# A change to a kernel

A Trainium2 kernel in Tile. Each change is traced through the code before it is run; then its result is given, and at the end why.

## The inputs

From the reference program:

~~~python
kernel_name = 'mk_prb_d1_jaxref_r2_1632b0'
~~~

The reference program's inputs, by name, type and shape:

~~~text
L0_attn_x: float32 [8, 1024, 512]
L0_attn_wq: float32 [512, 16, 32]
L0_attn_wk: float32 [512, 16, 32]
L0_attn_wv: float32 [512, 16, 32]
L0_attn_wo: float32 [512, 512]
L0_attn_omega: float32 [128, 32]
L0_attn_ln1_g: float32 [512]
L0_attn_ln1_b: float32 [512]
L0_attn_w1: float32 [512, 2048]
L0_attn_b1: float32 [2048]
L0_attn_w2: float32 [2048, 512]
L0_attn_b2: float32 [512]
L0_attn_ln2_g: float32 [512]
L0_attn_ln2_b: float32 [512]
L0_ffn_W_r: float32 [512, 512]
L0_ffn_W_k: float32 [512, 512]
L0_ffn_W_v: float32 [512, 512]
L0_ffn_mu_r: float32 [512]
L0_ffn_mu_k: float32 [512]
~~~

## The kernel

This version passes the check below.

~~~python
import math
from contextlib import ExitStack
from itertools import islice
import concourse.bass as bass
import concourse.tile as tile
from concourse import mybir
from concourse._compat import with_exitstack
F32 = mybir.dt.float32
F16 = mybir.dt.float16
I32 = mybir.dt.int32
AF = mybir.ActivationFunctionType
ALU = mybir.AluOpType
AX = mybir.AxisListType
PSUM = bass.MemoryType.PSUM
DRAM = bass.MemoryType.DRAM
NB, S, D = 8, 1024, 512
H, HK, M = 16, 32, 128
FF = 2048
NG = 4
BLK = 512
XO = 16
NBK = NB * S // BLK
SX = 4.0
SW = 256.0
SV = 16.0
SU = 16.0
SG = 16.0
SKA = 4.0
KSC = 32.0 ** -0.25
EPSP = 0.375
LNA = math.log(EPSP / (1e-6 * 128.0 ** 0.5))
SKV = 2.0 ** -2 / (2.0 ** 15 * SV)
L11 = 2.0 ** 11
KMODE = 'addd'
QMODE = ['ap', 'ap', 'ap', 'ap']
EQ_BUFS = 3
PQ_BUFS = 4
EARLY = {
    "v", "skk", "ekh", "ekl", "kvp0", "kvp1", "kvp2", "kvp3", "kvt", "kvr", "xt", "mxk", "bik", "nsq",
}
LOW = {"xb", "mhk", "mlk", "mhr", "mlr", "kh", "kl", "rsg", "xs", "df", "xm", "kr"}
FD0 = 56
FDEF = 6
CSLOT = 3
LASTF = 10
U2_BUFS = 5
WPOOL = {"v": 4, "k": 4, "q": 1, "fr": 0}
WSLOT = {1: ("v", "fk"), 3: ("fr", "k", "q"), 4: ("fv",), 8: ("o",)}
W2A = 8
CL = 6
CE = 10
WBM = 1
PREORD = [(0, 0), (0, 1), (0, 2), (0, 3), (1, 0), (1, 1), (1, 2), (1, 3)]
LANES = {
    "mlp": (0, 0.054, 9, 9, 0),
    "L": (0.184, 0.07),
    "big": (0.08, 0.117),
    "QB": (0.111, 0.254),
    "KB": (0, 0.173),
    "KC": (0.04, 0.117),
    "QD": (0.228, 0.057),
    "QE": (0.739, 0.19),
    "ns": (0.85, 0.1),
    "pl": (0.357, 0.01),
    "mix": (0.264, 0.155),
}
@with_exitstack
def block_kernel(ctx, tc, x, wq, wk, wv, wo, om3, ln1_g, ln1_b, w1, b1, w2, b2,
                 ln2_g, ln2_b, wr, wkk, wvv, mu_r, mu_k, out):
    nc = tc.nc
    dram = ctx.enter_context(tc.tile_pool(name="dram", bufs=1, space=DRAM))
    xn_d = [dram.tile([128, D], F32, name=f"xnd{i}") for i in range(NB * 8)]
    at_d = [dram.tile([128, D], F32, name=f"atd{i}") for i in range(NB * 8)]
    ff_d = [dram.tile([128, D], F32, name=f"ffd{i}") for i in range(NB * 8)]
    def split_w(pool, dst_h, dst_l, src, on_pool):
        st = pool.tile([128, 512], F32, name="wst", tag="e", bufs=4)
        nc.sync.dma_start(out=st, in_=src)
        nc.scalar.activation(dst_h, st, AF.Copy, scale=SW)
        if on_pool:
            nc.scalar.activation(st, st, AF.Copy, scale=SW)
            nc.gpsimd.tensor_tensor(dst_l, st, dst_h, ALU.subtract)
        else:
            nc.vector.scalar_tensor_tensor(dst_l, st, SW, dst_h, ALU.mult, ALU.subtract)
    def ln_stats(pool, ts, eps, tag, scale=1.0, bufs=2):
        n = len(ts)
        def sm(shape, nm, dt=F32):
            return pool.tile(shape, dt, name=nm + tag, tag=nm + tag, bufs=bufs)
        mv = sm([128, n, 2], "mv")
        for i, t in enumerate(ts):
            st = pool.tile([128, 6], F32, name="bst" + tag, tag="bst" + tag, bufs=bufs)
            nc.vector.bn_stats(st, t)
            nc.vector.bn_aggr(mv[:, i, :], st)
        v = sm([128, n], "va")
        nc.vector.tensor_scalar(v, mv[:, :, 1], eps, None, ALU.add)
        y = sm([128, n], "rs")
        yi = y.bitcast(I32)
        nc.vector.tensor_scalar(yi, v.bitcast(I32), 1, None, ALU.logical_shift_right)
        nc.vector.tensor_scalar(yi, yi, -1, 0x5F3759DF, ALU.mult, ALU.add)
        w = sm([128, n], "nw")
        for f in (1.0, 1.0, scale):
            nc.vector.tensor_tensor(w, v, y, ALU.mult)
            nc.vector.tensor_tensor(w, w, y, ALU.mult)
            nc.vector.tensor_scalar(w, w, -0.5 * f, 1.5 * f, ALU.mult, ALU.add)
            nc.vector.tensor_tensor(y, y, w, ALU.mult)
        return [(mv[:, i, 0:1], y[:, i:i + 1]) for i in range(n)]
    bctx = ExitStack()
    pmm = ctx.enter_context(tc.tile_pool(name="pmm", bufs=2, space=PSUM))
    mem = {"n": 0}
    def mmt(shape, name):
        mem["n"] += 1
        if "px" in mem and mem["n"] % 3 == 0:
            return mem["px"].tile(shape, F32, name=name, tag="mm")
        return pmm.tile(shape, F32, name=name, tag="mm")
    def mm3(ps, stat, mov, sel_s, sel_m):
        n = 0
        for c in range(4):
            for a, w in ((0, 0), (0, 1), (1, 0)):
                nc.tensor.matmul(
                    ps, sel_s(stat[a], c), sel_m(mov[w], c), start=(n == 0), stop=(n == 11)
                )
                n += 1
    def mlp_stage():
        lp = bctx.enter_context(tc.tile_pool(name="rB", bufs=1, side="right"))
        rp = []
        w1h = lp.tile([128, 16, 4, 128], F16, name="w1h")
        w1l = lp.tile([128, 16, 4, 128], F16, name="w1l")
        w2t = {}
        npiece = [0]
        def stl(shape, dt, name, bufs=2):
            return lp.tile(shape, dt, name=name, tag=name, bufs=bufs)
        def st(shape, dt, name, bufs=2):
            return rp[0].tile(shape, dt, name=name, tag=name, bufs=bufs)
        def split(dst_h, dst_l, src, view=lambda t: t):
            stg = stl([128, 512], F32, "stg", 3)
            nc.sync.dma_start(out=stg, in_=src)
            stg = view(stg)
            npiece[0] += 1
            if npiece[0] % WBM:
                nc.gpsimd.tensor_scalar(dst_h, stg, SW, None, ALU.mult)
            else:
                nc.scalar.activation(dst_h, stg, AF.Copy, scale=SW)
            nc.vector.scalar_tensor_tensor(dst_l, stg, SW, dst_h, ALU.mult, ALU.subtract)
        def load_w1(q):
            qs = slice(q * 4, q * 4 + 4)
            for c in range(4):
                split(
                    w1h[:, qs, c, :], w1l[:, qs, c, :],
                    w1[c * 128:(c + 1) * 128, q * 512:(q + 1) * 512],
                    lambda t: t.rearrange("p (f k) -> p f k", f=4),
                )
        def load_w2(fc):
            if fc == 0:
                w2t[0] = rp[0].tile([128, 16, 512], F16, name="w2h")
                w2t[1] = rp[0].tile([128, 16, 512], F16, name="w2l")
            split(w2t[0][:, fc, :], w2t[1][:, fc, :], w2[fc * 128:(fc + 1) * 128, :])
        def bvec(pool, src, name):
            t = pool.tile([128, D], F32, name=name, tag=name, bufs=1)
            nc.sync.dma_start(out=t, in_=src[None, :].to_broadcast([128, D]))
            return t
        gb = []
        x1T = {}
        x1b = {}
        x1s = {}
        def pre(n, t):
            if t == 0:
                x1b[n] = (st if n % 2 else stl)([128, 2, 4, BLK], F16, "x1b", 1)
                x1T[n] = (x1b[n][:, 0], x1b[n][:, 1])
                ts = []
                if n == 0:
                    gb.extend((bvec(lp, ln1_g, "g1"), bvec(lp, ln1_b, "be1")))
                for k in range(4):
                    s = (st if n % 2 else stl)([128, 512], F32, "x1", 4)
                    nc.sync.dma_start(out=s, in_=at_d[n * 4 + k])
                    xn = stl([128, 512], F32, "stg", 3)
                    nc.sync.dma_start(out=xn, in_=xn_d[n * 4 + k])
                    nc.vector.scalar_tensor_tensor(s, xn, 1.0 / SX, s, ALU.mult, ALU.add)
                    ts.append(s)
                x1s[n] = list(zip(ts, ln_stats(lp, ts, 1e-6, "P", bufs=2)))
            tt = slice(t * 128, (t + 1) * 128)
            x1, (mean, rs) = x1s[n][t]
            if n:
                nc.vector.tensor_scalar(x1, x1, mean, rs, ALU.subtract, ALU.mult)
                nc.gpsimd.tensor_tensor(x1, x1, gb[0], ALU.mult)
                nc.gpsimd.tensor_tensor(x1, x1, gb[1], ALU.add)
            else:
                nc.vector.scalar_tensor_tensor(x1, x1, mean, gb[0], ALU.subtract, ALU.mult)
                nc.vector.scalar_tensor_tensor(x1, x1, rs, gb[1], ALU.mult, ALU.add)
            hl = stl([128, 2, D], F16, "hl", 2)
            nc.scalar.activation(hl[:, 0, :], x1, AF.Copy, scale=SX)
            nc.vector.scalar_tensor_tensor(hl[:, 1, :], x1, SX, hl[:, 0, :], ALU.mult, ALU.subtract)
            nc.sync.dma_start(
                out=x1b[n][:, :, :, tt], in_=hl.rearrange("p z (c k) -> p (z c) k", c=4), transpose=True
            )
            if n:
                nc.gpsimd.tensor_tensor(x1, x1, bb2, ALU.add)
        gel = {}
        accs = {}
        def mlp1(n, fc):
            if "pw" in mem and fc % 2:
                ps = mem["pw"].tile([128, BLK], F32, name="psw1", tag="w1")
            else:
                ps = mmt([128, BLK], "psw0")
            mm3(ps, (w1h, w1l), x1T[n], lambda a, c: a[:, fc, c, :], lambda a, c: a[:, c, :])
            g = stl([128, BLK], F32, "g", 2)
            nc.scalar.activation(g, ps, AF.Gelu, scale=1.0 / (SX * SW), bias=b1t[:, fc:fc + 1])
            if n == NBK - 1 and fc >= LASTF:
                gg = mem["sp"].tile([128, 2, BLK], F16, name="gg", tag="oT", bufs=6)
                gh, gl = gg[:, 0], gg[:, 1]
            else:
                gh = st([128, BLK], F16, "gh", 2)
                gl = st([128, BLK], F16, "gl", 2)
            nc.vector.tensor_scalar(gh, g, SG, None, ALU.mult)
            nc.vector.scalar_tensor_tensor(gl, g, SG, gh, ALU.mult, ALU.subtract)
            gel[n, fc] = (gh, gl)
        def mlp2(n, fc, ts=range(4)):
            gh, gl = gel[n, fc]
            for t in ts:
                if fc == 0:
                    accs[n, t] = pacc.tile([128, 512], F32, name="acc", tag="acc")
                a = accs[n, t]
                tt = slice(t * 128, (t + 1) * 128)
                nc.tensor.matmul(a, gh[:, tt], w2t[0][:, fc, :], start=(fc == 0), stop=False)
                nc.tensor.matmul(a, gh[:, tt], w2t[1][:, fc, :], start=False, stop=False)
                nc.tensor.matmul(a, gl[:, tt], w2t[0][:, fc, :], start=False, stop=(fc == 15))
        def fin(n, tt=range(4)):
            ys = [x1s[n][t][0] for t in tt]
            xs = []
            for t in tt:
                i = n * 4 + t
                f = stl([128, 512], F32, "stg", 3)
                nc.sync.dma_start(out=f, in_=ff_d[i])
                xi = st([128, 512], F32, "xi", 2)
                nc.sync.dma_start(out=xi, in_=x[i * 128:(i + 1) * 128, :])
                nc.gpsimd.tensor_tensor(xi, xi, be2, ALU.add)
                nc.vector.scalar_tensor_tensor(xi, f, 0.5 / (SKA * SW), xi, ALU.mult, ALU.add)
                xs.append(xi)
            for t, y in zip(tt, ys):
                nc.vector.scalar_tensor_tensor(y, accs[n, t], 1.0 / (SG * SW), y, ALU.mult, ALU.add)
            for t, y, xi, (mean, rs) in zip(tt, ys, xs, ln_stats(rp[0], ys, 1e-6, "F", bufs=2)):
                i = n * 4 + t
                nc.vector.scalar_tensor_tensor(y, y, mean, g2, ALU.subtract, ALU.mult)
                nc.vector.scalar_tensor_tensor(y, y, rs, xi, ALU.mult, ALU.add)
                nc.sync.dma_start(out=out[i * 128:(i + 1) * 128, :], in_=y)
        b1t = lp.tile([128, 16], F32, name="b1t")
        nc.sync.dma_start(out=b1t, in_=b1)
        for f, t in PREORD:
            (load_w1(t) if f else pre(0, t))
            yield
        mem["low"].close()
        rp.append(bctx.enter_context(tc.tile_pool(name="lB", bufs=1)))
        bb2 = bvec(rp[0], b2, "bb2")
        mem["tail"]()
        pacc = bctx.enter_context(tc.tile_pool(name="pacc", bufs=4, space=PSUM, side="right", reuse_waits="tile"))
        for fc in range(W2A):
            load_w2(fc)
        for n in range(NBK):
            for fc in range(17):
                if n == 0 and fc + W2A < 16:
                    load_w2(fc + W2A)
                if fc < 16:
                    mlp1(n, fc)
                if fc >= 1 and (n < NBK - 1 or fc <= LASTF):
                    mlp2(n, fc - 1)
                if 6 <= fc < 10 and n + 1 < NBK:
                    pre(n + 1, fc - 6)
                yield
            if n == 0:
                for t in range(4):
                    x1 = x1s[0][t][0]
                    nc.gpsimd.tensor_tensor(x1, x1, bb2, ALU.add)
                g2 = bvec(rp[0], ln2_g, "g2")
                be2 = bvec(rp[0], ln2_b, "be2")
            if n < NBK - 1:
                fin(n)
                yield
        for t in range(4):
            for fc in range(LASTF, 16):
                mlp2(n, fc, (t,))
            fin(n, (t,))
    with ExitStack() as actx:
        early = ExitStack()
        low = ExitStack()
        proj = ExitStack()
        wp = ctx.enter_context(tc.tile_pool(name="wA", bufs=1))
        sp = ctx.enter_context(tc.tile_pool(name="spA", bufs=2))
        wL = low.enter_context(tc.tile_pool(name="wL", bufs=1))
        spL = low.enter_context(tc.tile_pool(name="spL", bufs=2))
        wE = early.enter_context(tc.tile_pool(name="wE", bufs=1, side="right"))
        spE = early.enter_context(tc.tile_pool(name="spE", bufs=2, side="right"))
        pac = proj.enter_context(tc.tile_pool(name="pac", bufs=2, space=PSUM))
        ppj = proj.enter_context(tc.tile_pool(name="ppj", bufs=3, space=PSUM, side="right"))
        def st(shape, dt, name, bufs=2):
            pool = spE if name in EARLY else spL if name in LOW else sp
            return pool.tile(shape, dt, name=name, tag=name, bufs=bufs)
        mem["px"] = proj.enter_context(tc.tile_pool(name="pmx", bufs=1, space=PSUM))
        P = {"pj": (ppj, "pj"), "ac": (pac, "ac")}
        def pst(shape, name, k):
            return P[k][0].tile(shape, F32, name=name, tag=P[k][1])
        ones16 = wp.tile([128, 128], F16)
        nc.gpsimd.memset(ones16, 1.0)
        oms = wp.tile([96, 128], F16)
        mur = wp.tile([128, 4], F32)
        muk = wp.tile([128, 4], F32)
        def consts():
            o3 = sp.tile([96, 128], F32, tag="e", bufs=4, name="o3")
            nc.sync.dma_start(out=o3, in_=om3)
            omf = sp.tile([96, 128], F16, tag="e", bufs=4, name="omf")
            nc.scalar.activation(omf, o3, AF.Copy, scale=SU)
            oml = sp.tile([96, 128], F16, tag="e", bufs=4, name="oml")
            nc.vector.scalar_tensor_tensor(oml, o3, SU, omf, ALU.mult, ALU.subtract)
            nc.vector.tensor_copy(oms[0:64, :], omf[0:64, :])
            nc.vector.tensor_copy(oms[64:96, :], oml[64:96, :])
            nc.sync.dma_start(out=mur, in_=mu_r)
            nc.sync.dma_start(out=muk, in_=mu_k)
        W = {}
        WSRC = {"v": wv, "k": wk, "q": wq, "fk": wkk, "fr": wr, "fv": wvv, "o": wo}
        def load_w(nm):
            pool = wE if nm in "vkq" else wp if nm == "o" else wL
            wh = pool.tile([128, 4, 512], F16, name="wh" + nm)
            wl = pool.tile([128, 4, 512], F16, name="wl" + nm)
            W[nm] = (wh, wl)
            for c in range(4):
                split_w(
                    sp, wh[:, c, :], wl[:, c, :], WSRC[nm][c * 128:(c + 1) * 128, :],
                    nm in WPOOL and c < WPOOL[nm],
                )
        xblk = {}
        xbt = {}
        xst = {}
        vt = {}
        stk = {}
        kst = {}
        nrm = {}
        qst = {}
        kvp = {}
        kvz = {}
        ots = {}
        def L(b, j):
            blk = j // 4
            i = b * 8 + j
            if j % 4 == 0:
                xb = st([128, 2, 4, XO + BLK], F16, "xb", 2)
                if blk == 0:
                    nc.gpsimd.memset(xb[:, :, :, XO - 1:XO], 0.0)
                else:
                    nc.gpsimd.tensor_copy(
                        xb[:, :, :, XO - 1:XO], xbt[b, blk - 1][:, :, :, XO + BLK - 1:XO + BLK]
                    )
                xbt[b, blk] = xb
                xblk[b, blk] = (xb[:, 0], xb[:, 1])
            xb = xbt[b, blk]
            if j % 2 == 0:
                ts = []
                for k in range(2):
                    xt = st([128, D], F32, "xt", 4)
                    nc.sync.dma_start(out=xt, in_=x[(i + k) * 128:(i + k + 1) * 128, :])
                    ts.append(xt)
                xst[b, j // 2] = list(zip(ts, ln_stats(spE, ts, 1e-5, "L", SX)))
            tt = slice((j % 4) * 128 + XO, (j % 4) * 128 + XO + 128)
            xt, (mean, rs) = xst[b, j // 2][j % 2]
            xn = xt
            nc.vector.tensor_scalar(xn, xt, mean, rs, ALU.subtract, ALU.mult)
            nc.sync.dma_start(out=xn_d[i], in_=xn)
            hl = st([128, 2, D], F16, "u2", U2_BUFS)
            nc.scalar.copy(hl[:, 0, :], xn)
            nc.gpsimd.tensor_tensor(hl[:, 1, :], xn, hl[:, 0, :], ALU.subtract)
            nc.sync.dma_start(
                out=xb[:, :, :, tt], in_=hl.rearrange("p z (c k) -> p (z c) k", c=4), transpose=True
            )
        def V(b, j):
            xp = xblk[b, j // 4]
            tt = slice((j % 4) * 128 + XO, (j % 4) * 128 + XO + 128)
            ps = mmt([128, 512], "psv")
            mm3(ps, xp, W["v"], lambda t, c: t[:, c, tt], lambda t, c: t[:, c, :])
            v = st([128, H, 65], F16, "v", 8)
            vt[b, j] = v
            nc.gpsimd.memset(v[:, :, 32:33], 1.0)
            p3 = ps.rearrange("p (h k) -> p h k", h=H)
            sc = SV / (SX * SW)
            nc.scalar.activation(v[:, :, 0:32], p3, AF.Copy, scale=sc)
            nc.vector.scalar_tensor_tensor(v[:, :, 33:65], p3, sc, v[:, :, 0:32], ALU.mult, ALU.subtract)
        def proj_a(kind, b, u):
            blk, g = divmod(u, NG)
            ps = mmt([128, 512], "psu")
            gs = slice(g * 128, (g + 1) * 128)
            mm3(
                ps, W[kind], xblk[b, blk], lambda t, c: t[:, c, gs], lambda t, c: t[:, c, XO:XO + BLK]
            )
            sc = KSC * SU / (SX * SW)
            u2 = st([128, 2, BLK], F16, "u2", U2_BUFS)
            nc.scalar.activation(u2[:, 0, :], ps, AF.Copy, scale=sc)
            nc.vector.scalar_tensor_tensor(u2[:, 1, :], ps, sc, u2[:, 0, :], ALU.mult, ALU.subtract)
            ud = dram.tile([128, 2, BLK], F16, name="ud", tag="ud" + kind, bufs=8)
            nc.sync.dma_start(out=ud, in_=u2)
            stk[kind, b, u] = ud
            uT = st([128, 2, 4, 128], F16, "u2", U2_BUFS)
            nc.sync.dma_start(out=uT, in_=u2.rearrange("p z (t k) -> p (z t) k", t=4), transpose=True)
            nrm[kind, b, u] = uT
        def norm(kind, b, u):
            uT = nrm[kind, b, u]
            us = st([128, 4, 4, 32], F32, "e", 4)
            nc.gpsimd.tensor_tensor(
                us.rearrange("p t h k -> p t (h k)"), uT[:, 0], uT[:, 1], ALU.add
            )
            us = us.rearrange("p t h k -> p (t h) k")
            nc.scalar.activation(us, us, AF.Square, scale=1.0 / SU)
            sq = st([128, 16], F32, "sq")
            nc.vector.tensor_reduce(sq, us, AX.X, ALU.add)
            nsq = st([128, 16], F32, "nsq" + kind, 3 if kind == "k" else 9)
            nc.vector.tensor_scalar(nsq, sq, -0.5, LNA, ALU.mult, ALU.add)
            nrm[kind, b, u] = nsq
        def proj_l(kind, b, u):
            ud = stk[kind, b, u]
            sk = st([96, 4, BLK], F16, "sk" + kind, 2)
            for r, z in ((0, 0), (32, 1), (64, 0)):
                nc.sync.dma_start(
                    out=sk[r:r + 32, :, :], in_=ud[:, z, :].rearrange("(j k) t -> k j t", j=4)
                )
            stk[kind, b, u] = sk
        def proj_tok(sk, t):
            pj = pst([128, 4, 128], "pj", "pj")
            for h in range(4):
                nc.tensor.matmul(
                    pj[:, h, :], sk[:, h, t * 128:(t + 1) * 128], oms, start=True, stop=True
                )
            return pj
        def exps(sk, t, nsq, kind):
            pj = proj_tok(sk, t)
            mx = st([128, 4], F32, "mx" + kind, 4)
            nc.vector.tensor_reduce(mx, pj, AX.X, ALU.max)
            bi = st([128, 4], F32, "bi" + kind, 4)
            nc.vector.scalar_tensor_tensor(
                bi, mx, -1.0 / (SU * SU), nsq[:, t * 4:t * 4 + 4], ALU.mult, ALU.add
            )
            e = st([128, 4, 128], F32, "e", 4)
            for h in range(4):
                nc.scalar.activation(
                    e[:, h, :], pj[:, h, :], AF.Exp, bias=bi[:, h:h + 1], scale=1.0 / (SU * SU)
                )
            return e
        def KB(b, u):
            sk = stk["k", b, u]
            nsq = nrm["k", b, u]
            kst[b, u] = []
            for t in range(4):
                yield
                e = exps(sk, t, nsq, "k")
                eh = st([128, 4, 128], F16, "ekh", 2)
                el = st([128, 4, 128], F16, "ekl", 2)
                if KMODE[t] == "v":
                    nc.vector.tensor_scalar(eh, e, EPSP, None, ALU.add)
                    nc.vector.scalar_tensor_tensor(el, e, EPSP, eh, ALU.add, ALU.subtract)
                else:
                    nc.vector.tensor_scalar(e, e, EPSP, None, ALU.add)
                    if KMODE[t] == "a":
                        nc.scalar.copy(eh, e)
                    else:
                        nc.vector.tensor_copy(eh, e)
                    nc.gpsimd.tensor_tensor(el, e, eh, ALU.subtract)
                kst[b, u].append((eh, el))
        def KC(b, u):
            blk, g = divmod(u, NG)
            ac = pst([128, 4, 65], "ackv", "ac")
            for t in range(4):
                if t:
                    yield
                eh, el = kst[b, u][t]
                v = vt[b, blk * 4 + t]
                for h in range(4):
                    hh = g * 4 + h
                    nc.tensor.matmul(
                        ac[:, h, :], eh[:, h, :], v[:, hh, :], start=(t == 0 and h == 0), stop=False,
                        skip_group_check=True,
                    )
                    nc.tensor.matmul(
                        ac[:, h, 0:33], el[:, h, :], v[:, hh, 0:33], start=False,
                        stop=(t == 3 and h == 3), skip_group_check=True,
                    )
            if blk == 0:
                kp = st([128, 4, 65], F32, f"kvp{g}", 1)
                nc.vector.tensor_copy(kp, ac)
                kvp[b, g] = kp
            else:
                kp = kvp[b, g]
                kt = st([128, 4, 65], F32, "kvt", 1)
                nc.vector.tensor_tensor(kt, kp, ac, ALU.add)
                nc.gpsimd.tensor_tensor(kt[:, :, 0:32], kt[:, :, 0:32], kt[:, :, 33:65], ALU.add)
                z = st([128, 4, 66], F16, f"kvz{g}", 1)
                nc.vector.tensor_scalar(z[:, :, 0:33], kt[:, :, 0:33], SKV, None, ALU.mult)
                kr = st([128, 4, 33], F32, "kvr", 1)
                nc.vector.scalar_tensor_tensor(
                    kr, kt[:, :, 0:33], SKV, z[:, :, 0:33], ALU.mult, ALU.subtract
                )
                nc.vector.tensor_scalar(z[:, :, 33:66], kr, L11, None, ALU.mult)
                kvz[b, g] = z
        def KD(b, u):
            blk, g = divmod(u, NG)
            if blk == 1:
                z = kvz[b, g]
                sm = pst([128, 4, 66], "acs", "ac")
                nc.tensor.matmul(sm, ones16, z, start=True, stop=True)
                ep = st([128, 4, 33], F32, f"eps{g}", 1)
                nc.scalar.activation(ep, sm[:, :, 33:66], AF.Copy, scale=EPSP / L11)
                nc.vector.scalar_tensor_tensor(ep, sm[:, :, 0:33], EPSP, ep, ALU.mult, ALU.add)
                kvz[b, g] = (z, ep)
        def QB(b, u):
            sk = stk["q", b, u]
            nsq = nrm["q", b, u]
            qst[b, u] = []
            for t in range(4):
                yield
                e = exps(sk, t, nsq, "q")
                eq = st([128, 2, 4, 128], F16, "eq", EQ_BUFS)
                if QMODE[t][0] == "a":
                    nc.scalar.copy(eq[:, 0], e)
                else:
                    nc.vector.tensor_copy(eq[:, 0], e)
                eng = nc.vector if QMODE[t][1] == "v" else nc.gpsimd
                eng.tensor_tensor(eq[:, 1], e, eq[:, 0], ALU.subtract)
                pq = st([128, 2, 4, 128], F16, "pq", PQ_BUFS)
                nc.sync.dma_start(out=pq, in_=eq.rearrange("p z h m -> p (z h) m"), transpose=True)
                qst[b, u].append(pq)
        def QD(b, u):
            blk, g = divmod(u, NG)
            z, ep = kvz[b, g]
            ot = ots[b, u] = st([128, 4, 128], F32, "ot", 2)
            for t in range(4):
                if t:
                    yield
                tt = slice(t * 128, (t + 1) * 128)
                ac = pst([128, 4, 66], "acn", "ac")
                for h in range(4):
                    pq = qst[b, u][t]
                    nc.tensor.matmul(
                        ac[:, h, :], pq[:, 0, h, :], z[:, h, :], start=True, stop=False, skip_group_check=True
                    )
                    nc.tensor.matmul(
                        ac[:, h, 0:33], pq[:, 1, h, :], z[:, h, 0:33], start=False, stop=True,
                        skip_group_check=True,
                    )
                nm = st([128, 4, 33], F32, "nm", 2)
                nc.vector.scalar_tensor_tensor(nm, ac[:, :, 33:66], 1.0 / L11, ep, ALU.mult, ALU.add)
                nc.vector.tensor_tensor(nm, ac[:, :, 0:33], nm, ALU.add)
                rc = st([128, 4], F32, "rc", 3)
                nc.vector.reciprocal(rc, nm[:, :, 32:33].rearrange("p h o -> p (h o)"))
                nc.gpsimd.tensor_tensor(
                    ot[:, t, :].rearrange("p (h k) -> p h k", h=4),
                    nm[:, :, 0:32],
                    rc[:, :, None].to_broadcast([128, 4, 32]),
                    ALU.mult,
                )
        def QE(b, u):
            ot = ots[b, u]
            o2 = st([128, 2, 4, 128], F16, "u2", U2_BUFS)
            nc.scalar.copy(o2[:, 0], ot)
            nc.gpsimd.tensor_tensor(o2[:, 1], ot, o2[:, 0], ALU.subtract)
            oT = st([128, 2, 4, 128], F16, "oT", 6)
            nc.sync.dma_start(out=oT, in_=o2.rearrange("p z t k -> p (z t) k"), transpose=True)
            ots[b, u] = (oT[:, 0], oT[:, 1])
        def O(b, j):
            i = b * 8 + j
            blk, t = divmod(j, 4)
            ps = mmt([128, 512], "pso")
            o4 = [[ots[b, blk * 4 + c][z] for c in range(4)] for z in range(2)]
            mm3(ps, o4, W["o"], lambda a, c: a[c][:, t, :], lambda t, c: t[:, c, :])
            so = st([128, D], F32, "so", 2)
            nc.scalar.activation(so, ps, AF.Copy, scale=1.0 / (SV * SW))
            nc.sync.dma_start(out=at_d[i], in_=so)
        HB = 256
        mixd = {}
        kact = {}
        rr = {}
        def mix(b, hb):
            blk, o = divmod(hb, 2)
            o = o * HB + XO - 1
            hh, ll = xblk[b, blk]
            res = {}
            for nm in ("k", "r"):
                res[nm] = (st([128, 4, HB], F16, "mh" + nm, 1), st([128, 4, HB], F16, "ml" + nm, 1))
            for c in range(4):
                if c:
                    yield
                xs = st([128, HB + 1], F32, "xs", 1)
                nc.gpsimd.tensor_tensor(xs, hh[:, c, o:o + HB + 1], ll[:, c, o:o + HB + 1], ALU.add)
                df = st([128, HB], F32, "df", 1)
                nc.gpsimd.tensor_tensor(df, xs[:, 1:HB + 1], xs[:, 0:HB], ALU.subtract)
                for nm, mu in (("k", muk), ("r", mur)):
                    xm = st([128, HB], F32, "xm", 2)
                    nc.vector.scalar_tensor_tensor(xm, df, mu[:, c:c + 1], xs[:, 0:HB], ALU.mult, ALU.add)
                    mh, ml = res[nm]
                    nc.scalar.copy(mh[:, c, :], xm)
                    nc.vector.tensor_tensor(ml[:, c, :], xm, mh[:, c, :], ALU.subtract)
            mixd[b, hb] = res
        def ffn_k(b, hb):
            kh, kl = kact[b, hb] = (st([128, 4, HB], F16, "kh", 1), st([128, 4, HB], F16, "kl", 1))
            for d2 in range(2):
                if d2:
                    yield
                ps = mmt([128, 2, HB], "psk")
                for e in range(2):
                    ds = slice((d2 * 2 + e) * 128, (d2 * 2 + e + 1) * 128)
                    mm3(ps[:, e, :], W["fk"], mixd[b, hb]["k"], lambda t, c: t[:, c, ds], lambda t, c: t[:, c, :])
                kr = st([128, 2, HB], F32, "kr", 2)
                nc.scalar.activation(kr, ps, AF.Relu, scale=SKA ** 0.5 / (SX * SW))
                nc.gpsimd.tensor_tensor(kr, kr, kr, ALU.mult)
                ks = slice(d2 * 2, d2 * 2 + 2)
                nc.scalar.copy(kh[:, ks, :], kr)
                nc.vector.tensor_tensor(kl[:, ks, :], kr, kh[:, ks, :], ALU.subtract)
        def ffn_r(b, j):
            hb, t = divmod(j, 2)
            ps = mmt([128, 512], "psr")
            tt = slice(t * 128, (t + 1) * 128)
            mm3(ps, mixd[b, hb]["r"], W["fr"], lambda a, c: a[:, c, tt], lambda a, c: a[:, c, :])
            r = st([128, 512], F32, "rsg", 2)
            nc.scalar.activation(r, ps, AF.Tanh, scale=0.5 / (SX * SW))
            rr[b, j] = r
        def ffn_o(b, j):
            hb, t = divmod(j, 2)
            ps = mmt([128, 512], "psf")
            tt = slice(t * 128, (t + 1) * 128)
            mm3(ps, kact[b, hb], W["fv"], lambda a, c: a[:, c, tt], lambda a, c: a[:, c, :])
            r = rr[b, j]
            nc.vector.scalar_tensor_tensor(r, r, 1.0, ps, ALU.add, ALU.mult)
            nc.sync.dma_start(out=ff_d[b * 8 + j], in_=r)
        NU = NB * 8
        def chain(*fs):
            for f in fs:
                r = f()
                if r is not None:
                    yield from r
                yield
        def slot(n):
            def at(f, lag, *pre):
                if 0 <= n - lag < NU:
                    b, u = divmod(n - lag, 8)
                    return [lambda: f(*pre, b, u)]
                return []
            def fat(f, lag):
                k = n - lag
                if k >= FD0:
                    k = max(k - FDEF, FD0) if k >= FD0 + FDEF else NU
                return [lambda: f(*divmod(k, 8))] if 0 <= k < NU else []
            big = at(V, 2) + at(proj_a, 4, "k") + at(proj_a, 4, "q")
            if n % 2 == 0:
                big += fat(lambda b, u: ffn_k(b, u // 2), 4) + fat(ffn_r, 4) + fat(ffn_r, 3)
            else:
                big += fat(lambda b, u: ffn_o(b, u - 1), 4) + fat(ffn_o, 4)
                big += at(O, 17) + at(O, 16)
            lanes = [
                (*LANES["L"], at(L, 0)),
                (*LANES["big"], big),
                (*LANES["QB"], at(QB, 11)),
                (*LANES["KB"], at(KB, 5)),
                (*LANES["KC"], at(KC, 6)),
                (*LANES["QD"], at(KD, 7) + at(QD, 12)),
                (*LANES["QE"], at(QE, 13)),
                (*LANES["ns"], at(norm, 4, "k") + at(norm, 4, "q")),
                (*LANES["pl"], at(proj_l, 4, "k") + at(proj_l, 10, "q")),
            ]
            if n % 2 == 1:
                lanes.append((*LANES["mix"], fat(lambda b, u: mix(b, u // 2), 3)))
            return [[off, k, st, chain(*fs)] for k, (off, st, fs) in enumerate(lanes) if fs]
        last = ExitStack()
        def tail_banks():
            proj.close()
            del mem["px"]
            pS = last.enter_context(tc.tile_pool(name="pS", bufs=2, space=PSUM, reuse_waits="tile"))
            P["pj"] = P["ac"] = (pS, "pS")
        mem["tail"] = tail_banks
        mem["low"] = low
        mem["sp"] = sp
        for n in range(NU + 21):
            if n == NU + CL:
                early.close()
                mlp = mlp_stage()
                pend = 8
            if n == CSLOT:
                consts()
            for nm in WSLOT.get(n, ()):
                load_w(nm)
            todo = slot(n)
            if n >= NU + CL:
                if n == NU + CE:
                    for _ in islice(mlp, pend):
                        pass
                cnt = LANES["mlp"][3]
                if n < NU + CE:
                    cnt = min(pend, LANES["mlp"][2])
                    pend -= cnt
                todo.append([LANES["mlp"][0 if n < NU + CE else 4], 99, LANES["mlp"][1], islice(mlp, cnt)])
            while todo:
                todo.sort(key=lambda q: q[:2])
                q = todo[0]
                try:
                    next(q[3])
                    q[0] += q[2]
                except StopIteration:
                    todo.pop(0)
    last.close()
    mem["pw"] = bctx.enter_context(tc.tile_pool(name="pw", bufs=2, space=PSUM, reuse_waits="tile"))
    for _ in mlp:
        pass
    bctx.close()
_INS = [
    "x", "wq", "wk", "wv", "wo", "om3", "ln1_g", "ln1_b", "w1", "b1", "w2", "b2",
    "ln2_g", "ln2_b", "wr", "wkk", "wvv", "mu_r", "mu_k",
]
def kernel(**inputs):
    import numpy as np
    import concourse.bacc as bacc
    from concourse.bass_utils import run_bass_kernel_spmd
    a = {k: np.asarray(v) for k, v in inputs.items()}
    A = lambda n: a["L0_attn_" + n]
    Fn = lambda n: a["L0_ffn_" + n]
    data = {
        "x": A("x").reshape(NB * S, D),
        "wq": A("wq").reshape(D, D),
        "wk": A("wk").reshape(D, D),
        "wv": A("wv").reshape(D, D),
        "wo": A("wo"),
        "om3": np.concatenate([A("omega").T] * 3, axis=0),
        "ln1_g": A("ln1_g"),
        "ln1_b": A("ln1_b"),
        "w1": A("w1"),
        "b1": A("b1").reshape(16, 128).T,
        "w2": A("w2"),
        "b2": A("b2"),
        "ln2_g": A("ln2_g"),
        "ln2_b": A("ln2_b"),
        "wr": Fn("W_r").T,
        "wkk": Fn("W_k").T,
        "wvv": Fn("W_v").T,
        "mu_r": Fn("mu_r").reshape(4, 128).T,
        "mu_k": Fn("mu_k").reshape(4, 128).T,
    }
    nc = bacc.Bacc("TRN2", target_bir_lowering=False, num_devices=1)
    arrays, args = {}, []
    for name in _INS:
        v = np.ascontiguousarray(data[name])
        arrays[f"in_{name}"] = v
        args.append(
            nc.dram_tensor(f"in_{name}", v.shape, mybir.dt.from_np(v.dtype), kind="ExternalInput").ap()
        )
    args.append(nc.dram_tensor("out_0", (NB * S, D), F32, kind="ExternalOutput").ap())
    with tile.TileContext(nc, schedule_with_timeline_sim=True) as tc:
        block_kernel(tc, *args)
    r = run_bass_kernel_spmd(nc, [arrays], core_ids=[0])
    return r.results[0]["out_0"].reshape(NB, S, D)
~~~

## The check

Each version is built for the chip and then run in the instruction-level simulator with its race detector on. The run must end, and the outputs must be finite and agree with the reference within bounds. A version can fail by a data race, a semaphore race, a deadlock, NaN or inf, wrong values, a read of memory that it has not written, or a refusal by the build. The simulator fills memory that was never written with NaN and refuses most reads of bytes that still belong to an earlier tile. Tile gives a tile its slot at its first write; tiles of one tag take their slots in the order in which the code first writes them, while other ready work may be reordered; a deadlock over slots is found when the kernel is built.

## Change 1, to the kernel above

~~~diff
--- before.py
+++ after.py
@@ -22,21 +22,20 @@
 NBK = NB * S // BLK
 SX = 4.0
 SW = 256.0
-SV = 16.0
+SV = 4.0
 SU = 16.0
 SG = 16.0
 SKA = 4.0
 KSC = 32.0 ** -0.25
 EPSP = 0.375
 LNA = math.log(EPSP / (1e-6 * 128.0 ** 0.5))
-SKV = 2.0 ** -2 / (2.0 ** 15 * SV)
-L11 = 2.0 ** 11
-KMODE = 'addd'
-QMODE = ['ap', 'ap', 'ap', 'ap']
+ZSUM = 2.0 ** 8
+BF16 = mybir.dt.bfloat16
+QLO = ['p', 'v', 'p', 'v']
 EQ_BUFS = 3
 PQ_BUFS = 4
 EARLY = {
-    "v", "skk", "ekh", "ekl", "kvp0", "kvp1", "kvp2", "kvp3", "kvt", "kvr", "xt", "mxk", "bik", "nsq",
+    "v", "skk", "ekh", "ekl", "kvp0", "kvp1", "kvp2", "kvp3", "xt", "mxk", "bik", "nsq",
 }
 LOW = {"xb", "mhk", "mlk", "mhr", "mlr", "kh", "kl", "rsg", "xs", "df", "xm", "kr"}
 FD0 = 56
@@ -298,6 +297,10 @@
             return P[k][0].tile(shape, F32, name=name, tag=P[k][1])
         ones16 = wp.tile([128, 128], F16)
         nc.gpsimd.memset(ones16, 1.0)
+        zmean = wp.tile([128, 128], BF16)
+        nc.gpsimd.memset(zmean, 1.0 / ZSUM)
+        epsc = wp.tile([128, 1], F32)
+        nc.gpsimd.memset(epsc, EPSP)
         oms = wp.tile([96, 128], F16)
         mur = wp.tile([128, 4], F32)
         muk = wp.tile([128, 4], F32)
@@ -349,15 +352,15 @@
                 xbt[b, blk] = xb
                 xblk[b, blk] = (xb[:, 0], xb[:, 1])
             xb = xbt[b, blk]
-            if j % 2 == 0:
+            if j % 4 == 0:
                 ts = []
-                for k in range(2):
+                for k in range(4):
                     xt = st([128, D], F32, "xt", 4)
                     nc.sync.dma_start(out=xt, in_=x[(i + k) * 128:(i + k + 1) * 128, :])
                     ts.append(xt)
-                xst[b, j // 2] = list(zip(ts, ln_stats(spE, ts, 1e-5, "L", SX)))
+                xst[b, blk] = list(zip(ts, ln_stats(spE, ts, 1e-5, "L", SX)))
             tt = slice((j % 4) * 128 + XO, (j % 4) * 128 + XO + 128)
-            xt, (mean, rs) = xst[b, j // 2][j % 2]
+            xt, (mean, rs) = xst[b, blk][j % 4]
             xn = xt
             nc.vector.tensor_scalar(xn, xt, mean, rs, ALU.subtract, ALU.mult)
             nc.sync.dma_start(out=xn_d[i], in_=xn)
@@ -447,16 +450,8 @@
                 e = exps(sk, t, nsq, "k")
                 eh = st([128, 4, 128], F16, "ekh", 2)
                 el = st([128, 4, 128], F16, "ekl", 2)
-                if KMODE[t] == "v":
-                    nc.vector.tensor_scalar(eh, e, EPSP, None, ALU.add)
-                    nc.vector.scalar_tensor_tensor(el, e, EPSP, eh, ALU.add, ALU.subtract)
-                else:
-                    nc.vector.tensor_scalar(e, e, EPSP, None, ALU.add)
-                    if KMODE[t] == "a":
-                        nc.scalar.copy(eh, e)
-                    else:
-                        nc.vector.tensor_copy(eh, e)
-                    nc.gpsimd.tensor_tensor(el, e, eh, ALU.subtract)
+                nc.scalar.activation(eh, e, AF.Identity, bias=epsc)
+                nc.vector.scalar_tensor_tensor(el, e, EPSP, eh, ALU.add, ALU.subtract)
                 kst[b, u].append((eh, el))
         def KC(b, u):
             blk, g = divmod(u, NG)
@@ -482,26 +477,30 @@
                 kvp[b, g] = kp
             else:
                 kp = kvp[b, g]
-                kt = st([128, 4, 65], F32, "kvt", 1)
+                kt = kp
                 nc.vector.tensor_tensor(kt, kp, ac, ALU.add)
                 nc.gpsimd.tensor_tensor(kt[:, :, 0:32], kt[:, :, 0:32], kt[:, :, 33:65], ALU.add)
-                z = st([128, 4, 66], F16, f"kvz{g}", 1)
-                nc.vector.tensor_scalar(z[:, :, 0:33], kt[:, :, 0:33], SKV, None, ALU.mult)
-                kr = st([128, 4, 33], F32, "kvr", 1)
-                nc.vector.scalar_tensor_tensor(
-                    kr, kt[:, :, 0:33], SKV, z[:, :, 0:33], ALU.mult, ALU.subtract
-                )
-                nc.vector.tensor_scalar(z[:, :, 33:66], kr, L11, None, ALU.mult)
-                kvz[b, g] = z
+                zb = st([128, 4], BF16, f"kvb{g}", 1)
+                nc.vector.tensor_copy(zb, kt[:, :, 32:33].rearrange("p h o -> p (h o)"))
+                kvz[b, g] = (kt, zb)
         def KD(b, u):
             blk, g = divmod(u, NG)
             if blk == 1:
-                z = kvz[b, g]
-                sm = pst([128, 4, 66], "acs", "ac")
-                nc.tensor.matmul(sm, ones16, z, start=True, stop=True)
+                kt, zb = kvz[b, g]
+                sm = pst([128, 4], "acs", "ac")
+                nc.tensor.matmul(sm, zmean, zb, start=True, stop=True)
+                rz = st([128, 4], F32, "kvr", 2)
+                nc.vector.reciprocal(rz, sm)
+                kn = kt[:, :, 0:33]
+                nc.vector.tensor_tensor(kn, kn, rz[:, :, None].to_broadcast([128, 4, 33]), ALU.mult)
+                z = st([128, 2, 4, 33], F16, f"kvz{g}", 1)
+                nc.vector.tensor_copy(z[:, 0], kn)
+                nc.vector.tensor_tensor(z[:, 1], kn, z[:, 0], ALU.subtract)
+                sm = pst([128, 4, 33], "acs", "ac")
+                nc.tensor.matmul(sm, ones16, z[:, 0], start=True, stop=False)
+                nc.tensor.matmul(sm, ones16, z[:, 1], start=False, stop=True)
                 ep = st([128, 4, 33], F32, f"eps{g}", 1)
-                nc.scalar.activation(ep, sm[:, :, 33:66], AF.Copy, scale=EPSP / L11)
-                nc.vector.scalar_tensor_tensor(ep, sm[:, :, 0:33], EPSP, ep, ALU.mult, ALU.add)
+                nc.scalar.activation(ep, sm, AF.Copy, scale=EPSP)
                 kvz[b, g] = (z, ep)
         def QB(b, u):
             sk = stk["q", b, u]
@@ -511,11 +510,8 @@
                 yield
                 e = exps(sk, t, nsq, "q")
                 eq = st([128, 2, 4, 128], F16, "eq", EQ_BUFS)
-                if QMODE[t][0] == "a":
-                    nc.scalar.copy(eq[:, 0], e)
-                else:
-                    nc.vector.tensor_copy(eq[:, 0], e)
-                eng = nc.vector if QMODE[t][1] == "v" else nc.gpsimd
+                nc.scalar.copy(eq[:, 0], e)
+                eng = nc.vector if QLO[t] == "v" else nc.gpsimd
                 eng.tensor_tensor(eq[:, 1], e, eq[:, 0], ALU.subtract)
                 pq = st([128, 2, 4, 128], F16, "pq", PQ_BUFS)
                 nc.sync.dma_start(out=pq, in_=eq.rearrange("p z h m -> p (z h) m"), transpose=True)
@@ -524,29 +520,31 @@
             blk, g = divmod(u, NG)
             z, ep = kvz[b, g]
             ot = ots[b, u] = st([128, 4, 128], F32, "ot", 2)
-            for t in range(4):
-                if t:
+            for p in range(2):
+                if p:
                     yield
-                tt = slice(t * 128, (t + 1) * 128)
-                ac = pst([128, 4, 66], "acn", "ac")
-                for h in range(4):
-                    pq = qst[b, u][t]
-                    nc.tensor.matmul(
-                        ac[:, h, :], pq[:, 0, h, :], z[:, h, :], start=True, stop=False, skip_group_check=True
-                    )
-                    nc.tensor.matmul(
-                        ac[:, h, 0:33], pq[:, 1, h, :], z[:, h, 0:33], start=False, stop=True,
-                        skip_group_check=True,
-                    )
-                nm = st([128, 4, 33], F32, "nm", 2)
-                nc.vector.scalar_tensor_tensor(nm, ac[:, :, 33:66], 1.0 / L11, ep, ALU.mult, ALU.add)
-                nc.vector.tensor_tensor(nm, ac[:, :, 0:33], nm, ALU.add)
-                rc = st([128, 4], F32, "rc", 3)
-                nc.vector.reciprocal(rc, nm[:, :, 32:33].rearrange("p h o -> p (h o)"))
-                nc.gpsimd.tensor_tensor(
-                    ot[:, t, :].rearrange("p (h k) -> p h k", h=4),
-                    nm[:, :, 0:32],
-                    rc[:, :, None].to_broadcast([128, 4, 32]),
+                ac = pst([128, 2, 4, 33], "acn", "ac")
+                for w in range(2):
+                    pq = qst[b, u][p * 2 + w]
+                    for h in range(4):
+                        for a, c in ((0, 0), (0, 1), (1, 0)):
+                            nc.tensor.matmul(
+                                ac[:, w, h, :], pq[:, a, h, :], z[:, c, h, :], start=(a + c == 0), stop=(a == 1),
+                                skip_group_check=True,
+                            )
+                nm = st([128, 2, 4, 33], F32, "nm", 2)
+                nc.vector.tensor_tensor(
+                    nm.rearrange("p w h k -> p w (h k)"),
+                    ac.rearrange("p w h k -> p w (h k)"),
+                    ep.rearrange("p h k -> p (h k)")[:, None, :].to_broadcast([128, 2, 132]),
+                    ALU.add,
+                )
+                rc = st([128, 8], F32, "rc", 3)
+                nc.vector.reciprocal(rc, nm[:, :, :, 32:33].rearrange("p w h o -> p (w h o)"))
+                nc.vector.tensor_tensor(
+                    ot[:, p * 2:p * 2 + 2, :].rearrange("p w (h k) -> p (w h) k", h=4),
+                    nm[:, :, :, 0:32].rearrange("p w h k -> p (w h) k"),
+                    rc[:, :, None].to_broadcast([128, 8, 32]),
                     ALU.mult,
                 )
         def QE(b, u):
~~~

### Trace

1. The hunks in order.
   - Constants: `SV` 16 to 4; `SKV`, `L11`, `KMODE` and `QMODE` go; `ZSUM`, `BF16` and `QLO` arrive. `EARLY` loses `kvt` and `kvr` but keeps `kvp0..3`.
   - New `wp` tiles `zmean` and `epsc`.
   - `L`: loads and statistics for four `xt` tiles at once, indexed by `xst[b, blk]`.
   - `KB`: ScalarE `Identity` with bias `epsc`, then a VectorE residue.
   - `KC`: `kt = kp` in place, plus a bf16 `kvb{g}`; `kvz` holds `(kt, zb)`.
   - `KD`: two PSUM tiles `acs`, `kvr` (2 buffers), `kvz{g}` now `[128,2,4,33]`, `eps{g}`.
   - `QB`: `QLO` picks the engine.
   - `QD`: two token tiles per PSUM tile `[128,2,4,33]`, `nm` doubled, `rc` widened to 8.

2. Constants. Do any removed names survive? `SKV`, `L11`, `KMODE` and `QMODE` were used only in `KC`, `KD`, `KB`, `QB` and `QD`, and all those lines are replaced. `SV` scales v by `SV / (SX * SW)` and `O` undoes it with `1.0 / (SV * SW)`. Consistent.

3. `zmean` and `epsc` are written by GpSimd memsets before any reader, in SBUF. The bias `epsc` is `[128,1]`, the pointer form that ACTIVATE takes. `zmean` and `zb` are both bf16.

4. `L`, first trip j=0: four `xt` tiles fill the four buffers. j=1,2,3 use indices 1,2,3. At j=4 new tiles k=0..3 need the buffers of j=0..3, whose last readers (the `xn_d` store, `scalar.copy`, the GpSimd subtract) are already issued and wait for nothing in j=4. Last trip: b=7, j=4 loads rows 60..63 of 64. No slot cycle, no index past the end.

5. `KB`: `eh = f16(e + 0.375)` and `el = (e + 0.375) - eh`. The values match the removed branches. `e` is read by both engines and then released.

6. Space, since pools sit near the limit; bytes per partition with 32-byte rounding. `wp`: 256+256+32+32+8192+256+32 = 9056. `sp`: e 8192, u2 10240, sq 128, nsqk 192, nsqq 576, skq 8192, mxq and biq 256, eq 6144, pq 8192, kvz 2176, eps 2176, nm 2112, rc 96, ot 4096, oT 12288, so 4096, kvb 128, kvr 64 = 69344. `wL` 24576, `spL` 41504. Sum 144480. `rB`: w1 32768, stg 6144, x1b 8192, x1 8192, hl 4096, g 4096, g1 and be1 4096, b1t 64, statistics 320 = 67968. Total 212448 against 208 KiB = 212992: it fits by 544. In the early phase the left side grows about 1.5 KiB and `spE` loses 1056+544, so that total hardly moves. Does `lB` fit later? 78400+67968+63808 = 210176, yes.

7. `KC`/`KD` arithmetic. `zb` is column 32 of `kt`, the sum of features. `zmean` makes its sum over m divided by 256, and `rz` is the reciprocal. Numerator and denominator columns carry the same factor, so it cancels in `nm * rc`, the bf16 rounding of `zb` included. A normalised column 32 is at most 256, inside fp16. `ep = EPSP * sum` has the same factor. Values hold.

8. PSUM. `acs` takes 16 bytes, then 528; `acn` takes 264 fp32 = 1056 bytes, inside a bank. In `QD` each (w,h) runs (0,0) start, (0,1), (1,0) stop before the next start. Does the next start, which the Trainium skill's PSUM page says clears bits over the whole bank, damage an earlier group? It clears bits, not data, and each earlier group is finished. Closed.

9. Slots of tag `ac`: `KC` may hold one bank over its yields; `KD` takes the other for the first `sm`, freed by `reciprocal`, then the second `sm`. The open `KC` group does not depend on `KD`. No cycle. PSUM operands: `tensor_tensor(kt, kp, ac)` and `nm` with `ac` and `ep` have one PSUM input each. GpSimd reads only SBUF.

10. Views in `QD`: `nm` steps 132 and 33 merge (4*33=132), and `ot` steps 128 and 32 merge (4*32=128). `ep` flattens to 132 and broadcasts over w. Each merge has one constant step.

11. Lifetimes, one batch. `KC(b,4+g)` is at slot 8b+g+10, `KD` at 8b+g+11, `QD(b,g)` at 8b+g+12 and `QD(b,4+g)` at 8b+g+16. The next `kvp{g}` write is at 8b+g+14, the next `kvz{g}` write at 8b+g+19. Single buffers hold in the steady state.

12. The last trip. `st` sends `kvp3` to `spE`, because `"kvp3"` is in `EARLY`. `spE` belongs to `early`, closed by `if n == NU + CL: early.close()` with `NU`=64 and `CL`=6, so at n=70, before `todo = slot(n)`. `KC(7,7)` runs at n=69. `KD` comes from `at(KD, 7)`: at n=70, n-7=63, giving b=7, u=7, blk=1, g=3. Its body now does `kn = kt[:, :, 0:33]`, a VectorE multiply in place on `kn`, then two more reads of it. `kt` is `kvp3`, whose pool has just been closed. Did the old `KD` do this? It read only `z` from `kvz3`, which is in `sp`, so `CL`=6 matched a last early use in `KC`. The change moved that use one slot past the close.

13. Who takes the bytes? In slot 70 the lane `mlp` starts at offset 0, before the `QD` lane at 0.228. Its first `next` enters `rB` with `side="right"`, 67968 bytes, covering the right-hand range of `wE` and `spE` (about 66.5 KiB). The traced work of `pre(0, ...)` and `load_w1` writes there. `KD(7,7)` then reads and writes through a handle whose range has been given away. A release built from all accessors only at the end could still include `KD` and order it; the printed lines do not settle that.

14. Weighing: arithmetic, PSUM groups, operands and space hold. The one fault is on a fixed slot: the read of `kvp3` in `KD(7,7)` after `early.close()`. The expected outcome is a refused read of bytes that have passed to another tile. A pass remains possible if the late accessor still delays the hand-over.

Verdict before the run: it reads memory that it has not written, or goes out of bounds (chance of passing: 30 in 100).

### Result

The version passed the check. It also gave the right result on a Trainium2 chip.

## Why change 1 passed

A near version was refused by the build:

~~~text
ValueError: Not enough space for pool "spE" with 44.9375 kb per partition, max_allocated=0 in MemoryType.SB. There was 38.625 kb per partition left
  Pool allocated at kernel.py:288
  line 744, in kernel: block_kernel(tc, *args)
~~~

From that version to this one:

~~~diff
--- before.py
+++ after.py
@@ -356,5 +356,5 @@
                 ts = []
                 for k in range(4):
-                    xt = st([128, D], F32, "xt", 6)
+                    xt = st([128, D], F32, "xt", 4)
                     nc.sync.dma_start(out=xt, in_=x[(i + k) * 128:(i + k + 1) * 128, :])
                     ts.append(xt)
@@ -478,5 +478,5 @@
             else:
                 kp = kvp[b, g]
-                kt = st([128, 4, 65], F32, f"kvt{g}", 1)
+                kt = kp
                 nc.vector.tensor_tensor(kt, kp, ac, ALU.add)
                 nc.gpsimd.tensor_tensor(kt[:, :, 0:32], kt[:, :, 0:32], kt[:, :, 33:65], ALU.add)
~~~

The change could have broken on SBUF space while `wE` and `spE` stand beside the four left pools. With 32-byte rounding, `spE` is v 16640, skk 8192, ekh and ekl 4096, kvp 4224, xt 8192, mxk and bik 256, statistics 320: 41920 bytes, 40.9375 KiB.

The near version's `"xt", 6` adds 4096 bytes, exactly its 44.9375. Its f`kvt{g}` is not in `EARLY`, so `st` puts four 1056-byte tiles in `sp`: 4.125 KiB less room, leaving 38.625. Here `kt = kp` restores the room to 42.75 and `"xt", 4` keeps the need at 40.9375, a margin of 1.8125 KiB. Either edit alone would still miss: 44.9375 against 42.75, or 40.9375 against 38.625 (not run). The deciding rule, pool need against space left, comes from the message.

Sharing `kvp{g}` is sound: `KC(b,4+g)` writes it at slot 8b+g+10, `KD` finishes at 8b+g+11, and the next first write is at 8b+g+14.

`KD(7,7)` touches `kvp3` after `early.close()`. Likely Tile orders the new owner of those bytes behind it, since it schedules on leaving the context and a tile's release depends on every accessor.

The trace in hindsight. Steps 12 and 13 found a real shift: `KD(7,7)` at n=70 runs its `kn` lines after `early.close()`. Step 14 then called it "The one fault", although step 13 had left open whether the release includes `KD`. It assumed that closing the pool frees bytes at that line. Scheduling happens after everything is traced, and the release waits for all accessors; `KD(7,7)` uses nothing from `rB`, so the wait makes no cycle. That was enough to favour a pass.

Step 6 is right that the early total hardly moves: about 1504 bytes more on the left, 1600 fewer in `spE`. It never formed that total, though it was within 5 KiB of the limit and is where the near version was refused. Its limit of 212992 is also slightly high: the message implies 43776 bytes left for `spE` here, while the trace's own sums with `wE` 24576 give 43936. Taking off those 160 bytes turns its `rB` margin of 544 into likely 384. Step 13 gives the range of `wE` and `spE` as about 66.5 KiB, but 24576 + 41920 is 66496 bytes, 64.9 KiB; only with that figure do the 67968 bytes of `rB` cover it, as the step says.

To carry over. When a change adds buffers or renames a tag that a name list such as `EARLY` routes, sum every pool open at that point and check which pool the new name reaches. When a last use moves past a pool's close, ask whether the tile's release still waits for that accessor and whether that wait can form a cycle, before calling it a fault.
